# Rebalancing the softmax-maximum and post-norm work across the vector, scalar and GpSimd engines, with a deeper first-pass lead and reordered loads and schedule

A Trainium2 kernel in raw Bass, reviewed for correctness before it was run.

## The reference

~~~python
import numpy as np
import jax
import jax.numpy as jnp
def _softmax(x, axis=-1):
    return jax.nn.softmax(x, axis=axis)
def _gelu(x):
    return jax.nn.gelu(x, approximate=True)
def _silu(x):
    return jax.nn.silu(x)
def _sigmoid(x):
    return jax.nn.sigmoid(x)
def _layernorm(x, axis=-1, eps=1e-05):
    m = jnp.mean(x, axis=axis, keepdims=True)
    v = jnp.var(x, axis=axis, keepdims=True)
    return (x - m) / jnp.sqrt(v + eps)
def _scatter_add(tgt, idx, src, axis=0):
    return tgt.at[idx].add(src)
def _segment_sum(src, seg, n):
    return jax.ops.segment_sum(src, seg, n)
kernel_name = 'mk_seq_postln_d1_jaxref_r8_b17c87'
def setup_inputs(seed: int=0):
    np.random.seed(seed)
    _w = jnp.asarray
    def _L0_attn_setup():
        import jax, jax.numpy as jnp
        import numpy as np
        B, N, D = (8, 128, 512)
        H = 8
        HEAD_DIM = D // H
        E = HEAD_DIM // H
        key = jax.random.key(seed)
        ks = jax.random.split(key, 7)
        s = 0.02
        return {'x': jax.random.normal(ks[0], (B, N, D), dtype=jnp.float32), 'Wqk_w': jax.random.normal(ks[1], (2 * HEAD_DIM, D), dtype=jnp.float32) * s, 'Wqk_b': jnp.zeros((2 * HEAD_DIM,), dtype=jnp.float32), 'Wv_w': jax.random.normal(ks[2], (HEAD_DIM, D), dtype=jnp.float32) * s, 'Wv_b': jnp.zeros((HEAD_DIM,), dtype=jnp.float32), 'Wo_w': jax.random.normal(ks[3], (D, HEAD_DIM), dtype=jnp.float32) * s, 'Wo_b': jnp.zeros((D,), dtype=jnp.float32)}
    _L0_attn_in = _L0_attn_setup()
    def _L0_ffn_setup():
        import jax, jax.numpy as jnp
        import numpy as np
        H = 512
        I = 1792
        G = 128
        def dequant(q, s, g=G):
            O, In = q.shape
            return (q.reshape(O, In // g, g).astype(s.dtype) * s[:, :, None]).reshape(O, In)
        key = jax.random.key(seed)
        ks = jax.random.split(key, 7)
        x = jax.random.normal(ks[0], (2, 256, H), dtype=jnp.float32)
        def mk_qlinear(kq, ksc, out_d, in_d):
            q = jax.random.randint(kq, (out_d, in_d), -8, 8, dtype=jnp.int32)
            s = jax.random.uniform(ksc, (out_d, in_d // G), dtype=jnp.float32, minval=0.005, maxval=0.02)
            return (q, s)
        gate_q, gate_s = mk_qlinear(ks[1], ks[2], I, H)
        up_q, up_s = mk_qlinear(ks[3], ks[4], I, H)
        down_q, down_s = mk_qlinear(ks[5], ks[6], H, I)
        return {'x': x, 'gate_q': gate_q, 'gate_s': gate_s, 'up_q': up_q, 'up_s': up_s, 'down_q': down_q, 'down_s': down_s}
    _L0_ffn_in = _L0_ffn_setup()
    _d = {'L0_attn_x': _L0_attn_in['x'], 'L0_attn_Wqk_w': _L0_attn_in['Wqk_w'], 'L0_attn_Wqk_b': _L0_attn_in['Wqk_b'], 'L0_attn_Wv_w': _L0_attn_in['Wv_w'], 'L0_attn_Wv_b': _L0_attn_in['Wv_b'], 'L0_attn_Wo_w': _L0_attn_in['Wo_w'], 'L0_attn_Wo_b': _L0_attn_in['Wo_b'], 'L0_ffn_gate_q': _L0_ffn_in['gate_q'], 'L0_ffn_gate_s': _L0_ffn_in['gate_s'], 'L0_ffn_up_q': _L0_ffn_in['up_q'], 'L0_ffn_up_s': _L0_ffn_in['up_s'], 'L0_ffn_down_q': _L0_ffn_in['down_q'], 'L0_ffn_down_s': _L0_ffn_in['down_s']}
    _x0 = _d['L0_attn_x']
    _d['L0_attn_x'] = jax.random.normal(jax.random.fold_in(jax.random.key(seed), 1), (2, 1024, 512), dtype=_x0.dtype)
    del _x0
    return _d
def reference(L0_attn_x, L0_attn_Wqk_w, L0_attn_Wqk_b, L0_attn_Wv_w, L0_attn_Wv_b, L0_attn_Wo_w, L0_attn_Wo_b, L0_ffn_gate_q, L0_ffn_gate_s, L0_ffn_up_q, L0_ffn_up_s, L0_ffn_down_q, L0_ffn_down_s):
    def _L0_attn_ref(x, Wqk_w, Wqk_b, Wv_w, Wv_b, Wo_w, Wo_b):
        import jax, jax.numpy as jnp
        import numpy as np
        B, N, D = (8, 128, 512)
        H = 8
        HEAD_DIM = D // H
        E = HEAD_DIM // H
        b, n, _ = x.shape
        qk = (x @ Wqk_w.T + Wqk_b).reshape(b, n, H, E, 2)
        q = jnp.transpose(qk[..., 0], (0, 2, 1, 3))
        k = jnp.transpose(qk[..., 1], (0, 2, 1, 3))
        v = (x @ Wv_w.T + Wv_b).reshape(b, n, H, E)
        v = jnp.transpose(v, (0, 2, 1, 3))
        scores = jnp.einsum('bhqd,bhkd->bhqk', q, k)
        attn = jax.nn.softmax(scores, axis=-1) / jnp.asarray(HEAD_DIM ** 0.5, x.dtype)
        out = jnp.einsum('bhsl,bhlv->bhsv', attn, v)
        out = jnp.transpose(out, (0, 2, 1, 3)).reshape(b, n, H * E)
        return out @ Wo_w.T + Wo_b
    def _L0_ffn_ref(x, gate_q, gate_s, up_q, up_s, down_q, down_s):
        import jax, jax.numpy as jnp
        import numpy as np
        H = 512
        I = 1792
        G = 128
        def dequant(q, s, g=G):
            O, In = q.shape
            return (q.reshape(O, In // g, g).astype(s.dtype) * s[:, :, None]).reshape(O, In)
        Wg = dequant(gate_q, gate_s)
        Wu = dequant(up_q, up_s)
        Wd = dequant(down_q, down_s)
        gate_score = jax.nn.silu(jnp.einsum('bsh,ih->bsi', x, Wg))
        intermediate = gate_score * jnp.einsum('bsh,ih->bsi', x, Wu)
        return jnp.einsum('bsi,hi->bsh', intermediate, Wd)
    x = L0_attn_x
    x = _layernorm(x + _L0_attn_ref(x, L0_attn_Wqk_w, L0_attn_Wqk_b, L0_attn_Wv_w, L0_attn_Wv_b, L0_attn_Wo_w, L0_attn_Wo_b), axis=-1)
    x = _layernorm(x + _L0_ffn_ref(x, L0_ffn_gate_q, L0_ffn_gate_s, L0_ffn_up_q, L0_ffn_up_s, L0_ffn_down_q, L0_ffn_down_s), axis=-1)
    return x
_drawn_inputs = setup_inputs
def setup_inputs(seed=0):
    import zlib
    import numpy as np
    out = dict(_drawn_inputs(seed))
    spreads = {'L0_attn_Wqk_b': (0.0, 0.8), 'L0_attn_Wv_b': (0.0, 0.8), 'L0_attn_Wo_b': (0.0, 0.1)}
    factors = {'L0_attn_Wqk_w': 8.0, 'L0_attn_Wv_w': 8.0, 'L0_attn_Wo_w': 8.0}
    for name, (base, spread) in spreads.items():
        noise = np.random.default_rng([zlib.crc32(name.encode()), seed]).standard_normal(out[name].shape)
        drawn = base * np.exp(spread * noise) if base else spread * noise
        out[name] = jnp.asarray(drawn.astype(out[name].dtype))
    for name, factor in factors.items():
        out[name] = (out[name] * factor).astype(out[name].dtype)
    return out
~~~

## The kernel before

This version passed the check below.

Parts that the change does not touch are left out, as marked.

~~~python
from contextlib import ExitStack
import numpy as np
import concourse.bass as bass
from concourse import mybir
ALU = mybir.AluOpType
ACT = mybir.ActivationFunctionType
F32 = mybir.dt.float32
F16 = mybir.dt.float16
I32 = mybir.dt.int32
AX = mybir.AxisListType
P = 128
B, N, D = 2, 1024, 512
T = B * N
H, E = 8, 8
HD = H * E
I = 1792
C = D // P
G = I // P
TB = 512
NB = T // TB
BT = TB // P
KT = N // P
KR = 96
TH = H // 2
ROWS = P // 2
MROW = 4 * E
PARTS = 4 * (1 + N // TB)
VC = 32
HG = 4
NG = H // HG
STEPS = NG * KT
ALL = NB * STEPS
FG = HG * BT * 2
FIRST = NB * NG * FG
AHEAD = FG + 8
TILES = NB * G
LAG = 3
NM = 6
HELD = 4
TINY = 2.0 ** -62
EPS = 1e-5
MINUS_ONES = float(np.array([0xBC00BC00], np.uint32).view(np.float32)[0])
def build(nc, x, xT, wqkT, bqk, wvT, bv, woT, gq, gs, uq, us, dq, ds, out):
    ctx = ExitStack()
    with ctx:
        def sb(name, shape, dt):
            return ctx.enter_context(nc.sbuf_tensor(name, shape, dt))
        def sem(name):
            return ctx.enter_context(nc.semaphore(name))
        stack = [sb(f"stack{b}", [P, 2 * TH * N], F16) for b in range(B)]
        qs = [stack[b][:, 0:TH * N].rearrange("p (k t n) -> p k t n", k=N // TB, t=TH) for b in range(B)]
        ks = [stack[b][:, TH * N:].rearrange("p (t n) -> p t n", t=TH) for b in range(B)]
# ... lines 53 to 107 left out
        ps = ctx.enter_context(nc.psum_tensor("ps", [P, 8, TB], F32))
        bank = [ps[:, k, :] for k in range(8)]
        AVB = 6
        VTB = (3, AVB)
        gbank, ubank = (bank[4], bank[7]), (bank[5], bank[6])
        RING = (4, 5, 7)
# ... lines 114 to 173 left out
        s_dr = [sem(f"down_group_scaled{c}") for c in range(C)]
        s_tf = sem("results_turned")
        s_tr = sem("results_added")
        s_res = sem("result_ready")
        s_out = sem("output_stored")
        block = ctx.enter_context(nc.Block())
        def ring_at(n):
            first = [("first", AHEAD + 4 * n + j, 0) for j in range(4) if AHEAD + 4 * n + j < FIRST]
            other = []
            f, r = divmod(n + 2, KT)
            if r == 0 and f < NB * NG:
                other.append(("M", f, 0))
            f, r = divmod(n - 9, KT)
            if r == 0 and 0 <= f:
                other.append(("avT", f, 0))
            u, r = divmod(n - STEPS, STEPS)
            if 0 <= u < NB - 1:
                if r == 2:
                    other.append(("attT", u, 0))
                if r in WO_AT:
                    other.append(("wo", u, WO_AT.index(r)))
            return first + other
        WO_AT = (4, 7, 10, 13)
        before = [("first", n, 0) for n in range(AHEAD)]
        before.insert(FG + 2, ("M", 0, 0))
        tail = [("avT", NB * NG - 1, 0), ("attT", NB - 1, 0)] + [("wo", NB - 1, k) for k in range(BT)]
        ring_order = before + [use for n in range(ALL) for use in ring_at(n)]
        BEFORE_TAIL = len(ring_order)
        ring_order = ring_order + tail
        ring_index = {use: i for i, use in enumerate(ring_order)}
        def ring_bank(*use):
            i = ring_index[use]
            return bank[RING[i % 3] if i < BEFORE_TAIL else (i - BEFORE_TAIL) % C]
        def ring_count(*use):
            return ring_index[use] + 1
        def reader(use):
            return "act" if use[0] in ("attT", "wo") else "dve"
        read_counts = []
        for i, use in enumerate(ring_order):
            read_counts.append(1 + sum(reader(other) == reader(use) for other in ring_order[:i]))
        def wait_read(engine, *use):
            engine.wait_ge(s_rr[reader(use)], read_counts[ring_index[use]])
        def wait_ring_read(engine, end):
            for name in ("dve", "act"):
                engine.wait_ge(s_rr[name], sum(reader(use) == name for use in ring_order[:end]))
        placed = [use for t in range(TH) for use in ((1, 0, t), (0, 0, t), (1, 1, t))] + [(0, 1, t) for t in range(TH)]
        PUT = (0, 1, AVB)
        def half_slots(kind, part):
            return slice(part, part + 3, 2) if kind == 0 else slice(2 * part, 2 * part + 2)
        def place_rows(engine, jj):
            for kind in range(2):
# ... lines 225 to 241 left out
        def slots_of_periods():
            slots, turns, t = {}, {}, 0
            ring = {0: [[tail[0]], [], [tail[1]], []], 1: [[use] for use in tail[2:6]]}
            for p in range(2 * TILES):
                slots[p] = [[("ring", *use) for use in uses] for uses in ring.get(p, [[]] * C)]
                if p < HELD or len(turns) == NB:
                    continue
                if t and t % G == 0 and t // G - 1 not in turns:
                    blk = t // G - 1
                    turns[blk] = p
                    slots[p] = [[], [("turn", blk, 0)], [("turn", blk, 1)], [("turn", blk, 2), ("turn", blk, 3)]]
                elif t < TILES and t + LAG <= p:
                    two = t + LAG < p and t % G < G - 1
                    downs = [("down", t + k, c) for k in range(1 + two) for c in range(C)]
                    slots[p] = [downs[k * (1 + two):(k + 1) * (1 + two)] for k in range(C)]
                    t += 1 + two
            return slots, turns
        slots, turns = slots_of_periods()
        PERIODS = max(p for p in slots if any(slots[p])) + 1
        def apply_by_dve(u):
            return u >= NB - 2
        def down_by_act(c):
            return c < C - 1
        @block.sync
        def _(sp):
            def load_xt(b):
                for k in range(2):
                    if b == 0 and k == 0:
                        sp.dma_start(wqk_s[:], wqkT).then_inc(s_wqk, 16)
                    for c in range(C):
                        q0 = (2 * b + k) * TB
                        sp.dma_start(xt[k][:, c, :], xT[c, :, q0:q0 + TB]).then_inc(s_xt[k][c], 16)
                    if b == 0 and k == 0:
                        sp.dma_start(bqk_s[:], bqk).then_inc(s_bqk, 16)
            load_xt(0)
            sp.dma_start(wv_s[:], wvT).then_inc(s_wv, 16)
            sp.dma_start(bv_s[:], bv).then_inc(s_wv, 16)
            sp.wait_ge(s_proj, 3)
            load_xt(1)
            sp.dma_start(wo_s[:], woT).then_inc(s_wo, 16)
            def max_rows(f):
                u, g = divmod(f, NG)
                sp.wait_ge(s_rr["dve"], read_counts[ring_index["M", f, 0]])
                sp.wait_ge(s_rf, ring_count("first", (f + 1) * FG - 1, 0))
                b, k = divmod(u, N // TB)
                for jj in range(2):
                    r = ROWS * jj + MROW
                    sp.dma_start(qs[b][r:r + 3, k, 2 * g:2 * g + 2, :],
                                 mrows[6 * BT * jj:6 * BT * (jj + 1), f % 2, :]).then_inc(s_mld[g], 16)
            max_rows(0)
            sp.dma_start(gs_s[:], gs).then_inc(s_sc, 16)
            sp.dma_start(us_s[:], us).then_inc(s_sc, 16)
            sp.dma_start(ds_s[:], ds).then_inc(s_sc, 16)
            sp.wait_ge(s_low, 3)
            sp.wait_ge(s_fill, 6)
            place_rows(sp, 1)
            max_rows(1)
            sp.dma_start(x1[:, 0:8, :], x[0:8].rearrange("t p n -> p t n")).then_inc(s_x[0], 16)
            max_rows(2)
            max_rows(3)
            for jj in range(2):
                sp.wait_ge(s_stk1[jj], 16 * PARTS)
            sp.wait_ge(s_vt, B)
            sp.dma_start(x1[:, 8:16, :], x[8:16].rearrange("t p n -> p t n")).then_inc(s_x[1], 16)
            def turn_x1(u):
                for t in range(BT):
                    sp.wait_ge(s_lo, BT * u + t + 1)
                    if u >= 2 and t == 0:
                        sp.wait_ge(s_av, (u - 1) * 2 * STEPS)
                    sp.dma_start_transpose(x1t[u][:, t, :, :], split[:, t, :, :].rearrange("p s d -> p (s d)"))\
                        .then_inc(s_x1t[u], 16)
            for f in range(4, NB * NG):
                max_rows(f)
                if f in (4, 6, 7):
                    turn_x1((4, 6, 7).index(f))
            turn_x1(NB - 1)
            for blk in range(NB - 1):
                sp.wait_ge(s_res, BT * (blk + 1))
                sp.dma_start(out[blk * BT:(blk + 1) * BT].rearrange("t p n -> p t n"),
                             x1[:, blk * BT:(blk + 1) * BT, :]).then_inc(s_out, 16)
            for t in range(T // P - BT, T // P):
                sp.wait_ge(s_res, t + 1)
                sp.dma_start(out[t], x1[:, t, :]).then_inc(s_out, 16)
            sp.wait_ge(s_out, 16 * (NB - 1 + BT))
        @block.gpsimd
        def _(pool):
            nc.gpsimd.memset(ident[:], 0.0).then_inc(s_id, 1)
            pool.wait_ge(s_id, 1)
            nc.gpsimd.affine_select(out=ident[:], in_=ident[:], compare_op=ALU.not_equal, fill=1.0, base=0,
                                    pattern=[[-1, P]], channel_multiplier=1).then_inc(s_id, 1)
            nc.gpsimd.memset(kbias[:], 0.0).then_inc(s_fill, 1)
            nc.gpsimd.memset(onerow[:], 1.0).then_inc(s_pick, 1)
            nc.gpsimd.memset(pick[:].bitcast(F32), 0.0).then_inc(s_pick, 1)
            pool.wait_ge(s_fill, 1)
            pool.wait_ge(s_pick, 2)
            pool.wait_ge(s_id, 2)
            for kind in range(2):
                for part in range(2):
                    for t in range(TH):
                        own = pick[:, kind, part, t, :].rearrange("p (j s e) -> p j s e", j=2, e=E)
                        src = ident[:, kind * HD:(kind + 1) * HD].rearrange("p (j e t) -> p j e t", j=2, t=TH)
                        nc.gpsimd.tensor_copy(own[:, :, half_slots(kind, part), :],
                                              src[:, :, :, t].unsqueeze(2).to_broadcast([P, 2, 2, E])).then_inc(s_pick, 1)
            pool.wait_ge(s_pick, 18)
            nc.gpsimd.tensor_copy(ident16[:], ident[:]).then_inc(s_id, 1)
            pool.wait_ge(s_id, 3)
            for jj in range(2):
                r = ROWS * jj + MROW
                nc.gpsimd.memset(kbias[r:r + 3, :], -1.0).then_inc(s_fill, 1)
            pool.wait_ge(s_fill, 3)
            nc.gpsimd.memset(stack[1][:].bitcast(F32), 0.0).then_inc(s_fill, 1)
            pool.wait_ge(s_fill, 4)
            for jj in range(2):
                r = ROWS * jj + MROW
                nc.gpsimd.memset(stack[1][r:r + 3, TH * N:].bitcast(F32), MINUS_ONES).then_inc(s_fill, 1)
            def inverse(n, tiles=slice(0, BT)):
                pool.wait_ge(s_st, n + 1)
                nc.gpsimd.tensor_scalar(veps[:, tiles], mv[:, tiles, 1], EPS, None, ALU.add).then_inc(s_ve, 1)
                pool.wait_ge(s_ve, n + 1)
                nc.gpsimd.tensor_tensor(rstd[:, tiles], veps[:, tiles], mhalf[:, tiles], ALU.pow).then_inc(s_rstd, 1)
            for c in range(C):
                pool.wait_ge(s_xt[1][c], 32)
            for c in range(C):
                pool.dma_start(wg[:, c, :], gq[c]).then_inc(s_gu, 16)
                pool.dma_start(wu[:, c, :], uq[c]).then_inc(s_gu, 16)
            pool.wait_ge(s_high, 4)
            pool.wait_ge(s_fill, 6)
            pool.wait_ge(s_put, len(placed))
            nc.gpsimd.tensor_tensor(low, qkf, high, ALU.subtract).then_inc(s_low, 1)
            pool.wait_ge(s_low, 3)
            place_rows(pool, 0)
            for g in range(0, G, G // 2):
                pool.dma_start(wd[:, g:g + G // 2, :], dq[g:g + G // 2].rearrange("g p n -> p g n"))\
                    .then_inc(s_dq, 16)
            def x1_parts(u, t):
                n = BT * u + t
                pool.wait_ge(s_x1, n + 1)
                if u and t == 0:
                    pool.wait_ge(s_x1t[u - 1], 16 * BT)
                nc.gpsimd.tensor_copy(split[:, t, 0, :], x1[:, n, :]).then_inc(s_hi, 1)
                pool.wait_ge(s_hi, n + 1)
                nc.gpsimd.tensor_tensor(split[:, t, 1, :], x1[:, n, :], split[:, t, 0, :], ALU.subtract)\
                  .then_inc(s_lo, 1)
            def apply(n, done, tiles=range(BT)):
                pool.wait_ge(s_rstd, n + 1)
                for t in tiles:
                    x1_t = x1[:, (n % NB) * BT + t, :]
                    nc.gpsimd.tensor_scalar(x1_t, x1_t, mv[:, t, 0:1], rstd[:, t:t + 1], ALU.subtract, ALU.mult)\
                      .then_inc(done, 1)
            def add_attention(u, t):
                n = BT * u + t
                if t == 0:
                    pool.wait_ge(s_x[u * TB // N], 16)
                wait_read(pool, "wo", u, t)
                nc.gpsimd.tensor_tensor(x1[:, n, :], wob[:, t, :], x1[:, n, :], ALU.add).then_inc(s_add, 1)
            for u in range(NB - 1):
                for t in range(BT):
                    add_attention(u, t)
                inverse(u)
                if not apply_by_dve(u):
                    apply(u, s_x1)
                    for t in range(BT):
                        x1_parts(u, t)
            def inner_parts(t):
                pool.wait_ge(s_us[t % 2], C * (t // 2 + 1))
                if t >= NM:
                    pool.wait_ge(s_df[C - 1], t - NM + 1)
                nc.gpsimd.tensor_copy(mparts[:, 0, t % NM, :], sg[t % 2]).then_inc(s_mh, 1)
                pool.wait_ge(s_mh, t + 1)
                nc.gpsimd.tensor_tensor(mparts[:, 1, t % NM, :], sg[t % 2], mparts[:, 0, t % NM, :], ALU.subtract)\
                  .then_inc(s_ml, 1)
            for t in range(BT):
                add_attention(NB - 1, t)
            for p in range(PERIODS):
                if 2 <= p < TILES + 2:
                    inner_parts(p - 2)
                if 5 <= p < 5 + BT:
                    x1_parts(NB - 2, p - 5)
                if p == 10:
                    inverse(NB - 1)
                if 11 <= p < 11 + BT:
                    x1_parts(NB - 1, p - 11)
                for blk in range(NB - 1):
                    if p == turns[blk] + 3:
                        inverse(NB + blk)
                    if turns[blk] + 3 <= p < turns[blk] + 3 + BT:
                        apply(NB + blk, s_res, [p - turns[blk] - 3])
            for k in range(BT):
                inverse(2 * NB - 1 + k, slice(k, k + 1))
        @block.scalar
        def _(act):
            def project_qk(b):
                for k in range(2):
                    act.wait_ge(s_proj, 3 * b + k + 1)
                    if b and k == 0:
                        act.wait_ge(s_low, 2)
                    nc.scalar.activation(qkf[:, k * TB:(k + 1) * TB], bank[k], ACT.Identity, bias=bqk_s[:])\
# ... lines 439 to 446 left out
            def high_parts(b):
                act.wait_ge(s_unit, 3 * b + 3)
                if b:
                    act.wait_ge(s_put, len(placed))
                for k in range(2):
                    cols = slice(k * TB, (k + 1) * TB)
                    if b:
                        nc.scalar.activation(qkf[:, cols], qkf[:, cols], ACT.Copy, scale=unit[:, b:b + 1])\
                          .then_inc(s_scaled, 1)
                        act.wait_ge(s_scaled, k + 1)
                        nc.scalar.activation(high[:, cols], qkf[:, cols], ACT.Copy).then_inc(s_high, 1)
                    else:
                        nc.scalar.activation(high[:, cols], qkf[:, cols], ACT.Copy, scale=unit[:, b:b + 1])\
                          .then_inc(s_high, 1)
            def keep(n):
# ... lines 462 to 466 left out
                else:
                    nc.scalar.activation(qs[0][:, k, t, :], bank[PUT[n % 3]], ACT.Copy).then_inc(s_kept, 1)
            def exps(n):
                for pair in range(2):
# ... lines 471 to 473 left out
                        act.wait_ge(s_av, n - 1)
                    nc.scalar.activation(pbuf[:, pi % 4, :].rearrange("p (a n) -> p a n", a=2),
                                         ps[:, 2 * (pi % 2):2 * (pi % 2) + 2, :], ACT.Exp,
                                         scale=gamma[:, n // (ALL // B):n // (ALL // B) + 1]).then_inc(s_exp, 1)
            def av_out(f):
                act.wait_ge(s_av, (f + 1) * KT)
                if f >= 2:
                    act.wait_ge(s_rf, ring_count("avT", f - 2, 0))
                nc.scalar.activation(avt[:, f % 2, :], bank[AVB], ACT.Copy).then_inc(s_ave, 1)
            def wo_out(u, t):
                act.wait_ge(s_rf, ring_count("wo", u, t))
                if u:
                    act.wait_ge(s_add, BT * (u - 1) + t + 1)
                nc.scalar.activation(wob[:, t, :], ring_bank("wo", u, t), ACT.Copy).then_inc(s_rr["act"], 1)
            def att_out(u):
                act.wait_ge(s_rf, ring_count("attT", u, 0))
                nc.scalar.activation(attT[:], ring_bank("attT", u, 0)[0:KR, :], ACT.Copy).then_inc(s_rr["act"], 1)
            def ring_use(kind, u, k):
                if kind == "attT":
                    att_out(u)
                if kind == "wo":
                    wo_out(u, k)
            act.wait_ge(s_const, 1)
            nc.scalar.activation(warm[:], mhalf[:, 0:1], ACT.Identity)
            act.wait_ge(s_bqk, 16)
            project_qk(0)
            high_parts(0)
            act.wait_ge(s_fill, 3)
            for n in range(3):
                keep(n)
            project_v(0)
            for n in range(3, len(placed)):
                keep(n)
            project_qk(1)
            project_v(1)
            high_parts(1)
            for n in range(ALL):
                exps(n)
                if n and n % KT == 0:
                    av_out(n // KT - 1)
                for use in ring_at(n):
                    ring_use(*use)
            av_out(NB * NG - 1)
            act.wait_ge(s_ratio, 2)
            act.wait_ge(s_av, ALL)
            def scale_gate(t, c):
                act.wait_ge(s_gf[t % 2], C * (t // 2) + c + 1)
                nc.scalar.activation(gbank[t % 2], gbank[t % 2], ACT.Copy, scale=gr[:, t % G, c:c + 1])\
                  .then_inc(s_gs[t % 2], 1)
            def silu(t):
# ... lines 524 to 528 left out
            def down_out(t, c):
# ... lines 530 to 533 left out
                else:
                    dst, scl = y[:, blk % 2, c, :], ds_s[:, c, i:i + 1]
                    if blk >= 2:
                        act.wait_ge(s_tf, BT * (blk - 1))
                nc.scalar.activation(dst, bank[c], ACT.Copy, scale=scl).then_inc(s_dr[c], 1)
            def slot(p, k):
                for what, *args in slots[p][k]:
# ... lines 541 to 558 left out
        def _(pe):
            def projections(b):
                def qk(k, c):
                    pe.wait_ge(s_xt[k][c], 16 * (b + 1))
                    if b and c == 0:
                        pe.wait_ge(s_projr, 3 * b)
                        pe.wait_ge(s_kept, len(placed))
                    mm = nc.tensor.matmul(bank[k], wqk_s[:, c, :], xt[k][:, c, :], start=(c == 0), stop=(c == C - 1))
                    if c == C - 1:
# ... lines 568 to 594 left out
                return [(qk, k, c) for k in range(2) for c in range(C)] + [(v, 0), (v, 1), (turn_tops,), (v, 2), (v, 3),
                                                                           (cast_scales,), (vt,)]
            def put(n):
                kind, k, t = placed[n]
                if n == 0:
# ... lines 600 to 608 left out
            def first_pass(n):
# ... lines 610 to 612 left out
                if b == 0 and qt == 0 and jj == 0:
                    pe.wait_ge(s_kept, 3 * t + 2 + half if k == 0 else 3 * TH + t + 1)
                elif n == 2 * H * BT * 2:
                    for half1 in s_stk1:
                        pe.wait_ge(half1, 16 * PARTS)
                rows = slice(ROWS * jj, ROWS * (jj + 1))
                nc.tensor.matmul(ring_bank("first", n, 0), qs[b][rows, k, t, qt * P:(qt + 1) * P],
                                 ks[b][rows, t, half * TB:(half + 1) * TB], start=True, stop=True).then_inc(s_rf, 1)
            def ring_use(kind, u, k):
                i = ring_index[kind, u, k]
# ... lines 623 to 632 left out
                if kind == "M":
                    pe.wait_ge(s_mrow, u + 1)
                    mm = nc.tensor.transpose(dst[0:3 * HG * BT, :].bitcast(F16)[:, 0:P], mp[:, u % 2, :], ident16[:])
                elif kind == "avT":
# ... lines 637 to 639 left out
                elif kind == "attT":
                    wait_read(pe, "avT", NG * u + 1, 0)
                    for t in range(BT):
                        mm = nc.tensor.transpose(dst[0:KR, t * P:(t + 1) * P], att[:, t, :], ident[:])
                else:
                    if k == 0:
                        pe.wait_ge(s_wo, 16)
                        wait_read(pe, "attT", u, 0)
                    mm = nc.tensor.matmul(dst, attT[:, k * P:(k + 1) * P], wo_s[:], start=True, stop=True)
                mm.then_inc(s_rf, 1)
            def scores(n, pair):
                u, s = divmod(n, STEPS)
# ... lines 652 to 654 left out
                if kt == 0 and pair == 0:
                    pe.wait_ge(s_mld[g], 16 * 2 * (u + 1))
                if pi >= 2:
                    pe.wait_ge(s_exp, pi - 1)
# ... lines 659 to 668 left out
            def av(n):
# ... lines 670 to 675 left out
                if kt == 0 and n:
                    pe.wait_ge(s_ave, n // KT)
                for j in range(HG):
                    mm = nc.tensor.matmul(bank[AVB][j * VC:(j + 1) * VC, :], vst[b][:, kt, g * HG + j, :],
                                          pbuf[:, (2 * n + j // 2) % 4, (j % 2) * TB:(j % 2 + 1) * TB],
                                          start=(kt == 0), stop=(kt == KT - 1))
                mm.then_inc(s_av, 1)
            def piece(p):
                p[0](*p[1:])
            pe.wait_ge(s_still, 1)
            for _ in range(10):
                nc.tensor.matmul(bank[7], still[:, 0:P], still[:], start=True, stop=True)
            pe.wait_ge(s_wqk, 16)
            pieces = projections(0)
            turn_v = pieces.pop()
            for n, p in enumerate(pieces):
                if n == 2 * C:
                    pe.wait_ge(s_wv, 32)
                piece(p)
            for n in range(2):
                put(n)
            later = [(put, n) for n in range(2, 6)] + [turn_v] + [(put, n) for n in range(6, len(placed))]
            later += projections(1)
            for n, use in enumerate(before):
                ring_use(*use)
                if n % 2:
                    for _ in range(2 if len(later) > 15 else 1):
                        piece(later.pop(0))
            for p in later:
                piece(p)
            for n in range(ALL):
                uses = ring_at(n)
                early = 2 if uses and uses[0][0] == "first" else 0
                scores(n, 0)
                for use in uses[0:early]:
                    ring_use(*use)
                scores(n, 1)
                for use in uses[early:]:
                    ring_use(*use)
                if n:
                    av(n - 1)
            av(ALL - 1)
            def gate(t, c):
                blk, i = divmod(t, G)
                if t >= 2 or c:
                    pe.wait_ge(s_gs[t % 2], C * (t // 2) + c)
# ... lines 722 to 725 left out
            def up(t, c):
# ... lines 727 to 729 left out
                elif t == 1:
                    pe.wait_ge(s_ave, NB * NG)
                for a in range(2):
                    mm = nc.tensor.matmul(ubank[t % 2], wu[:, c, i * P:(i + 1) * P], x1v[blk][:, a, c, :, :],
                                          start=(c == 0 and a == 0), stop=(a == 1), skip_group_check=True)
                mm.then_inc(s_uf[t % 2], 1)
            def down(t, c):
# ... lines 737 to 739 left out
                if t == 0 and c == 0:
                    pe.wait_ge(s_dq, 32)
                    wait_ring_read(pe, len(ring_order))
                if t:
                    pe.wait_ge(s_dr[c], t)
# ... lines 745 to 777 left out
        def _(dve):
# ... lines 779 to 793 left out
            def scale_row(b):
# ... lines 795 to 805 left out
                nc.vector.tensor_tensor(row[:, 6:7], row[:, 2:3], row[:, 3:4], ALU.mult).then_inc(s_row, 1)
            def place_scales(b):
                dve.wait_ge(s_cast, b + 1)
                for kind in range(2):
# ... lines 810 to 812 left out
            def low_parts():
                dve.wait_ge(s_unit, 3)
                for k in range(2):
                    cols = slice(k * TB, (k + 1) * TB)
                    dve.wait_ge(s_high, k + 1)
                    nc.vector.scalar_tensor_tensor(out=low[:, cols], in0=qkf[:, cols], scalar=unit[:, 0:1],
                                                   in1=high[:, cols], op0=ALU.mult, op1=ALU.subtract).then_inc(s_low, 1)
            def place_v(b):
                dve.wait_ge(s_vt, b + 1)
# ... lines 822 to 824 left out
            def reduce(n):
                u, g, tt, qt, half, jj = first_unit(n)
                f, qh = NG * u + g, (2 * jj + tt) * BT + qt
                dve.wait_ge(s_rf, ring_count("first", n, 0))
                nc.vector.tensor_reduce(mxh[:, f % 2, qh, half:half + 1], ring_bank("first", n, 0), AX.X, ALU.max)\
                  .then_inc(s_rr["dve"], 1)
            def combine(f):
                wait_read(dve, "first", (f + 1) * FG - 1, 0)
                if f >= 2:
                    dve.wait_ge(s_rf, ring_count("M", f - 2, 0))
                nc.vector.tensor_tensor(mx[:, f % 2, :], mxh[:, f % 2, :, 0], mxh[:, f % 2, :, 1], ALU.max)\
                  .then_inc(s_mxc, 1)
                part = [mp[:, f % 2, :].rearrange("p (j i q) -> p i j q", j=2, i=3)[:, i, :, :] for i in range(3)]
                top = mx[:, f % 2, :].rearrange("p (j q) -> p j q", j=2)
                rest = mres[:].rearrange("p (j q) -> p j q", j=2)
                dve.wait_ge(s_mxc, f + 1)
                nc.vector.tensor_copy(part[0], top).then_inc(s_msp, 1)
                dve.wait_ge(s_msp, 3 * f + 1)
                nc.vector.tensor_tensor(rest, top, part[0], ALU.subtract).then_inc(s_msp, 1)
                dve.wait_ge(s_msp, 3 * f + 2)
                nc.vector.tensor_copy(part[1], rest).then_inc(s_msp, 1)
                dve.wait_ge(s_msp, 3 * f + 3)
                nc.vector.tensor_tensor(part[2], rest, part[1], ALU.subtract).then_inc(s_mrow, 1)
            def max_out(f):
                dve.wait_ge(s_rf, ring_count("M", f, 0))
                if f >= 2:
                    dve.wait_ge(s_mld[f % NG], 16 * 2 * (f // NG))
                nc.vector.tensor_copy(mrows[:, f % 2, :], ring_bank("M", f, 0)[0:3 * HG * BT, :].bitcast(F16)[:, 0:P])\
                  .then_inc(s_rr["dve"], 1)
            def normalise(f):
                dve.wait_ge(s_rf, ring_count("avT", f, 0))
                g = f % NG
                src = ring_bank("avT", f, 0).rearrange("p (t h v) -> p t h v", t=BT, h=HG)
                nc.vector.reciprocal(rec[:], src[:, :, :, E]).then_inc(s_rec, 1)
                dve.wait_ge(s_rec, f + 1)
                dst = att[:, :, g * HG * E:(g + 1) * HG * E].rearrange("p t (h e) -> p t h e", h=HG)
                nc.vector.tensor_tensor(dst, src[:, :, :, 0:E], rec[:].unsqueeze(3).to_broadcast([P, BT, HG, E]),
                                        ALU.mult).then_inc(s_rr["dve"], 1)
            def attention_stats(u, t):
                dve.wait_ge(s_add, BT * u + t + 1)
                nc.vector.bn_stats(st[:, t, :], x1[:, u * BT + t, :]).then_inc(s_bn, 1)
            def mean_variance(n):
                dve.wait_ge(s_bn, BT * (n + 1))
                if n > NB:
                    dve.wait_ge(s_res, BT * (n - NB))
                elif n:
                    dve.wait_ge(s_x1, BT * n)
                for t in range(BT):
                    op = nc.vector.bn_aggr(mv[:, t, :], st[:, t, :])
                op.then_inc(s_st, 1)
            def apply(u, tiles=range(BT)):
                dve.wait_ge(s_rstd, u + 1)
                for t in tiles:
                    x1_t = x1[:, u * BT + t, :]
                    nc.vector.tensor_scalar(x1_t, x1_t, mv[:, t, 0:1], rstd[:, t:t + 1], ALU.subtract, ALU.mult)\
                      .then_inc(s_x1, 1)
            def scale_ratios():
                dve.wait_ge(s_sc, 48)
# ... lines 883 to 895 left out
            row_maxima(0)
            scale_row(0)
            place_scales(0)
            low_parts()
            def ring_use(kind, u, k):
                if kind == "first":
                    reduce(u)
                    if (u + 1) % FG == 0:
                        combine(u // FG)
                elif kind == "M":
                    max_out(u)
                elif kind == "avT":
                    normalise(u)
            for n, use in enumerate(before):
                ring_use(*use)
                if n == 7:
                    place_v(0)
                if n == 32:
                    row_maxima(1)
                if n == AHEAD - 2:
                    scale_row(1)
            place_scales(1)
            for n in range(ALL):
                for use in ring_at(n):
                    ring_use(*use)
                if n == 0:
                    place_v(1)
                if n > STEPS and n % STEPS >= 14:
                    for k in range(2):
                        attention_stats(n // STEPS - 1, 2 * (n % STEPS - 14) + k)
                if n > STEPS and n % STEPS == 15:
                    mean_variance(n // STEPS - 1)
                if n == STEPS:
                    scale_ratios()
            def scale_up(t, c):
                dve.wait_ge(s_uf[t % 2], C * (t // 2) + c + 1)
                if t == 0 and c == 0:
                    dve.wait_ge(s_ratio, 2)
                nc.vector.tensor_scalar(ubank[t % 2], ubank[t % 2], ur[:, t % G, c:c + 1], None, ALU.mult)\
                  .then_inc(s_us[t % 2], 1)
            def product(t):
# ... lines 937 to 950 left out
            def add_result(blk, k):
                n = BT * blk + k
                dve.wait_ge(s_tf, n + 1)
                nc.vector.tensor_tensor(x1[:, n, :], bank[k], x1[:, n, :], ALU.add).then_inc(s_tr, 1)
            def result_stats(blk, k):
                n = BT * blk + k
                dve.wait_ge(s_tr, n + 1)
                nc.vector.bn_stats(st[:, k, :], x1[:, n, :]).then_inc(s_bn, 1)
            def slot(p, k):
                for what, *args in slots[p][k]:
                    if what == "ring":
                        ring_use(*args)
                    elif what == "down" and not down_by_act(args[1]):
                        down_out(*args)
                    elif what == "turn" and args[0] < NB - 1:
                        add_result(*args)
            for p in range(PERIODS):
                slot(p, 0)
                if p < TILES:
                    scale_up(p, 0)
                if 1 <= p <= TILES:
                    scale_up(p - 1, 2)
                slot(p, 1)
                if p in (3, 4):
                    for k in range(2):
                        attention_stats(NB - 1, 2 * (p - 3) + k)
                if 5 <= p < 5 + BT:
                    apply(NB - 2, [p - 5])
                if p == 9:
                    mean_variance(NB - 1)
                if 11 <= p < 11 + BT:
                    apply(NB - 1, [p - 11])
                for blk in range(NB - 1):
                    if p in (turns[blk] + 1, turns[blk] + 2):
                        for k in range(2):
                            result_stats(blk, 2 * (p - turns[blk] - 1) + k)
                    if p == turns[blk] + 2:
                        mean_variance(NB + blk)
                slot(p, 2)
                if p < TILES:
                    scale_up(p, 1)
# ... lines 992 to 1006 left out
def kernel(L0_attn_x, L0_attn_Wqk_w, L0_attn_Wqk_b, L0_attn_Wv_w, L0_attn_Wv_b, L0_attn_Wo_w, L0_attn_Wo_b,
# ... lines 1008 to 1035 left out
    args = [nc.dram_tensor(name, a.shape, mybir.dt.from_np(a.dtype), kind="ExternalInput").ap()
            for name, a in arrays.items()]
    out = nc.dram_tensor("out", (T // P, P, D), F32, kind="ExternalOutput").ap()
# ... lines 1039 to 1042 left out
~~~

## The change

The change takes work off the vector engine during the attention phase. The three-way fp16 split of the row maxima moves to GpSimd, and the copy of the turned maxima out of PSUM moves to the scalar engine. The first pass runs 44 score tiles ahead instead of 40, so each maximum after the first is turned one step earlier. Projection pieces are spread more evenly between first-pass matmuls. The layernorm work of blocks 1 to 3 moves into the FFN periods on a regular six-period spacing, and the first residual load is issued earlier.

~~~diff
--- before.py
+++ after.py
@@ -31,9 +31,9 @@
 STEPS = NG * KT
 ALL = NB * STEPS
 FG = HG * BT * 2
 FIRST = NB * NG * FG
-AHEAD = FG + 8
+AHEAD = FG + 12
 TILES = NB * G
 LAG = 3
 NM = 6
 HELD = 4
@@ -179,9 +179,9 @@
         block = ctx.enter_context(nc.Block())
         def ring_at(n):
             first = [("first", AHEAD + 4 * n + j, 0) for j in range(4) if AHEAD + 4 * n + j < FIRST]
             other = []
-            f, r = divmod(n + 2, KT)
+            f, r = divmod(n + 3, KT)
             if r == 0 and f < NB * NG:
                 other.append(("M", f, 0))
             f, r = divmod(n - 9, KT)
             if r == 0 and 0 <= f:
@@ -192,11 +192,11 @@
                     other.append(("attT", u, 0))
                 if r in WO_AT:
                     other.append(("wo", u, WO_AT.index(r)))
             return first + other
-        WO_AT = (4, 7, 10, 13)
+        WO_AT = (4, 6, 7, 8)
         before = [("first", n, 0) for n in range(AHEAD)]
-        before.insert(FG + 2, ("M", 0, 0))
+        before.insert(FG + 4, ("M", 0, 0))
         tail = [("avT", NB * NG - 1, 0), ("attT", NB - 1, 0)] + [("wo", NB - 1, k) for k in range(BT)]
         ring_order = before + [use for n in range(ALL) for use in ring_at(n)]
         BEFORE_TAIL = len(ring_order)
         ring_order = ring_order + tail
@@ -206,9 +206,9 @@
             return bank[RING[i % 3] if i < BEFORE_TAIL else (i - BEFORE_TAIL) % C]
         def ring_count(*use):
             return ring_index[use] + 1
         def reader(use):
-            return "act" if use[0] in ("attT", "wo") else "dve"
+            return "act" if use[0] in ("attT", "wo", "M") else "dve"
         read_counts = []
         for i, use in enumerate(ring_order):
             read_counts.append(1 + sum(reader(other) == reader(use) for other in ring_order[:i]))
         def wait_read(engine, *use):
@@ -258,9 +258,9 @@
             return slots, turns
         slots, turns = slots_of_periods()
         PERIODS = max(p for p in slots if any(slots[p])) + 1
         def apply_by_dve(u):
-            return u >= NB - 2
+            return u >= 1
         def down_by_act(c):
             return c < C - 1
         @block.sync
         def _(sp):
@@ -280,9 +280,9 @@
             load_xt(1)
             sp.dma_start(wo_s[:], woT).then_inc(s_wo, 16)
             def max_rows(f):
                 u, g = divmod(f, NG)
-                sp.wait_ge(s_rr["dve"], read_counts[ring_index["M", f, 0]])
+                sp.wait_ge(s_rr["act"], read_counts[ring_index["M", f, 0]])
                 sp.wait_ge(s_rf, ring_count("first", (f + 1) * FG - 1, 0))
                 b, k = divmod(u, N // TB)
                 for jj in range(2):
                     r = ROWS * jj + MROW
@@ -291,13 +291,13 @@
             max_rows(0)
             sp.dma_start(gs_s[:], gs).then_inc(s_sc, 16)
             sp.dma_start(us_s[:], us).then_inc(s_sc, 16)
             sp.dma_start(ds_s[:], ds).then_inc(s_sc, 16)
+            sp.dma_start(x1[:, 0:8, :], x[0:8].rearrange("t p n -> p t n")).then_inc(s_x[0], 16)
             sp.wait_ge(s_low, 3)
             sp.wait_ge(s_fill, 6)
             place_rows(sp, 1)
             max_rows(1)
-            sp.dma_start(x1[:, 0:8, :], x[0:8].rearrange("t p n -> p t n")).then_inc(s_x[0], 16)
             max_rows(2)
             max_rows(3)
             for jj in range(2):
                 sp.wait_ge(s_stk1[jj], 16 * PARTS)
@@ -311,11 +311,12 @@
                     sp.dma_start_transpose(x1t[u][:, t, :, :], split[:, t, :, :].rearrange("p s d -> p (s d)"))\
                         .then_inc(s_x1t[u], 16)
             for f in range(4, NB * NG):
                 max_rows(f)
-                if f in (4, 6, 7):
-                    turn_x1((4, 6, 7).index(f))
-            turn_x1(NB - 1)
+                if f == 5:
+                    turn_x1(0)
+            for u in range(1, NB):
+                turn_x1(u)
             for blk in range(NB - 1):
                 sp.wait_ge(s_res, BT * (blk + 1))
                 sp.dma_start(out[blk * BT:(blk + 1) * BT].rearrange("t p n -> p t n"),
                              x1[:, blk * BT:(blk + 1) * BT, :]).then_inc(s_out, 16)
@@ -363,10 +364,23 @@
                 pool.wait_ge(s_xt[1][c], 32)
             for c in range(C):
                 pool.dma_start(wg[:, c, :], gq[c]).then_inc(s_gu, 16)
                 pool.dma_start(wu[:, c, :], uq[c]).then_inc(s_gu, 16)
+            def split_max(f):
+                part = [mp[:, f % 2, :].rearrange("p (j i q) -> p i j q", j=2, i=3)[:, i, :, :] for i in range(3)]
+                top = mx[:, f % 2, :].rearrange("p (j q) -> p j q", j=2)
+                rest = mres[:].rearrange("p (j q) -> p j q", j=2)
+                pool.wait_ge(s_mxc, f + 1)
+                nc.gpsimd.tensor_copy(part[0], top).then_inc(s_msp, 1)
+                pool.wait_ge(s_msp, 3 * f + 1)
+                nc.gpsimd.tensor_tensor(rest, top, part[0], ALU.subtract).then_inc(s_msp, 1)
+                pool.wait_ge(s_msp, 3 * f + 2)
+                nc.gpsimd.tensor_copy(part[1], rest).then_inc(s_msp, 1)
+                pool.wait_ge(s_msp, 3 * f + 3)
+                nc.gpsimd.tensor_tensor(part[2], rest, part[1], ALU.subtract).then_inc(s_mrow, 1)
+            pool.wait_ge(s_fill, 6)
+            split_max(0)
             pool.wait_ge(s_high, 4)
-            pool.wait_ge(s_fill, 6)
             pool.wait_ge(s_put, len(placed))
             nc.gpsimd.tensor_tensor(low, qkf, high, ALU.subtract).then_inc(s_low, 1)
             pool.wait_ge(s_low, 3)
             place_rows(pool, 0)
@@ -393,16 +407,19 @@
                 if t == 0:
                     pool.wait_ge(s_x[u * TB // N], 16)
                 wait_read(pool, "wo", u, t)
                 nc.gpsimd.tensor_tensor(x1[:, n, :], wob[:, t, :], x1[:, n, :], ALU.add).then_inc(s_add, 1)
-            for u in range(NB - 1):
-                for t in range(BT):
-                    add_attention(u, t)
-                inverse(u)
-                if not apply_by_dve(u):
-                    apply(u, s_x1)
+            for f in range(1, NB * NG):
+                split_max(f)
+                u, odd = divmod(f - 3, 2)
+                if f >= 3 and odd == 0:
                     for t in range(BT):
-                        x1_parts(u, t)
+                        add_attention(u, t)
+                if f == 4:
+                    inverse(0)
+                    apply(0, s_x1)
+                    for t in range(BT):
+                        x1_parts(0, t)
             def inner_parts(t):
                 pool.wait_ge(s_us[t % 2], C * (t // 2 + 1))
                 if t >= NM:
                     pool.wait_ge(s_df[C - 1], t - NM + 1)
@@ -414,14 +431,13 @@
                 add_attention(NB - 1, t)
             for p in range(PERIODS):
                 if 2 <= p < TILES + 2:
                     inner_parts(p - 2)
-                if 5 <= p < 5 + BT:
-                    x1_parts(NB - 2, p - 5)
-                if p == 10:
-                    inverse(NB - 1)
-                if 11 <= p < 11 + BT:
-                    x1_parts(NB - 1, p - 11)
+                for u in range(1, NB):
+                    if p == 6 * u - 4:
+                        inverse(u)
+                    if 6 * u - 3 <= p < 6 * u - 3 + BT:
+                        x1_parts(u, p - 6 * u + 3)
                 for blk in range(NB - 1):
                     if p == turns[blk] + 3:
                         inverse(NB + blk)
                     if turns[blk] + 3 <= p < turns[blk] + 3 + BT:
@@ -479,8 +495,14 @@
                 act.wait_ge(s_av, (f + 1) * KT)
                 if f >= 2:
                     act.wait_ge(s_rf, ring_count("avT", f - 2, 0))
                 nc.scalar.activation(avt[:, f % 2, :], bank[AVB], ACT.Copy).then_inc(s_ave, 1)
+            def max_out(f):
+                act.wait_ge(s_rf, ring_count("M", f, 0))
+                if f >= 2:
+                    act.wait_ge(s_mld[f % NG], 16 * 2 * (f // NG))
+                nc.scalar.activation(mrows[:, f % 2, :], ring_bank("M", f, 0)[0:3 * HG * BT, :].bitcast(F16)[:, 0:P],
+                                     ACT.Copy).then_inc(s_rr["act"], 1)
             def wo_out(u, t):
                 act.wait_ge(s_rf, ring_count("wo", u, t))
                 if u:
                     act.wait_ge(s_add, BT * (u - 1) + t + 1)
@@ -492,8 +514,10 @@
                 if kind == "attT":
                     att_out(u)
                 if kind == "wo":
                     wo_out(u, k)
+                if kind == "M":
+                    max_out(u)
             act.wait_ge(s_const, 1)
             nc.scalar.activation(warm[:], mhalf[:, 0:1], ACT.Identity)
             act.wait_ge(s_bqk, 16)
             project_qk(0)
@@ -504,8 +528,9 @@
             project_v(0)
             for n in range(3, len(placed)):
                 keep(n)
             project_qk(1)
+            max_out(0)
             project_v(1)
             high_parts(1)
             for n in range(ALL):
                 exps(n)
@@ -691,19 +716,17 @@
             for n, p in enumerate(pieces):
                 if n == 2 * C:
                     pe.wait_ge(s_wv, 32)
                 piece(p)
-            for n in range(2):
+            for n in range(3):
                 put(n)
-            later = [(put, n) for n in range(2, 6)] + [turn_v] + [(put, n) for n in range(6, len(placed))]
+            later = [(put, n) for n in range(3, 6)] + [turn_v] + [(put, n) for n in range(6, len(placed))]
+            closely = len(later)
             later += projections(1)
             for n, use in enumerate(before):
                 ring_use(*use)
-                if n % 2:
-                    for _ in range(2 if len(later) > 15 else 1):
-                        piece(later.pop(0))
-            for p in later:
-                piece(p)
+                if later and (n < closely or n % 2):
+                    piece(later.pop(0))
             for n in range(ALL):
                 uses = ring_at(n)
                 early = 2 if uses and uses[0][0] == "first" else 0
                 scores(n, 0)
@@ -833,25 +856,8 @@
                 if f >= 2:
                     dve.wait_ge(s_rf, ring_count("M", f - 2, 0))
                 nc.vector.tensor_tensor(mx[:, f % 2, :], mxh[:, f % 2, :, 0], mxh[:, f % 2, :, 1], ALU.max)\
                   .then_inc(s_mxc, 1)
-                part = [mp[:, f % 2, :].rearrange("p (j i q) -> p i j q", j=2, i=3)[:, i, :, :] for i in range(3)]
-                top = mx[:, f % 2, :].rearrange("p (j q) -> p j q", j=2)
-                rest = mres[:].rearrange("p (j q) -> p j q", j=2)
-                dve.wait_ge(s_mxc, f + 1)
-                nc.vector.tensor_copy(part[0], top).then_inc(s_msp, 1)
-                dve.wait_ge(s_msp, 3 * f + 1)
-                nc.vector.tensor_tensor(rest, top, part[0], ALU.subtract).then_inc(s_msp, 1)
-                dve.wait_ge(s_msp, 3 * f + 2)
-                nc.vector.tensor_copy(part[1], rest).then_inc(s_msp, 1)
-                dve.wait_ge(s_msp, 3 * f + 3)
-                nc.vector.tensor_tensor(part[2], rest, part[1], ALU.subtract).then_inc(s_mrow, 1)
-            def max_out(f):
-                dve.wait_ge(s_rf, ring_count("M", f, 0))
-                if f >= 2:
-                    dve.wait_ge(s_mld[f % NG], 16 * 2 * (f // NG))
-                nc.vector.tensor_copy(mrows[:, f % 2, :], ring_bank("M", f, 0)[0:3 * HG * BT, :].bitcast(F16)[:, 0:P])\
-                  .then_inc(s_rr["dve"], 1)
             def normalise(f):
                 dve.wait_ge(s_rf, ring_count("avT", f, 0))
                 g = f % NG
                 src = ring_bank("avT", f, 0).rearrange("p (t h v) -> p t h v", t=BT, h=HG)
@@ -901,31 +907,30 @@
                 if kind == "first":
                     reduce(u)
                     if (u + 1) % FG == 0:
                         combine(u // FG)
-                elif kind == "M":
-                    max_out(u)
                 elif kind == "avT":
                     normalise(u)
             for n, use in enumerate(before):
                 ring_use(*use)
                 if n == 7:
                     place_v(0)
                 if n == 32:
                     row_maxima(1)
-                if n == AHEAD - 2:
+                if n == 38:
                     scale_row(1)
-            place_scales(1)
+                if n == 43:
+                    place_scales(1)
             for n in range(ALL):
                 for use in ring_at(n):
                     ring_use(*use)
                 if n == 0:
                     place_v(1)
-                if n > STEPS and n % STEPS >= 14:
+                if n in (STEPS + 9, STEPS + 10):
                     for k in range(2):
-                        attention_stats(n // STEPS - 1, 2 * (n % STEPS - 14) + k)
-                if n > STEPS and n % STEPS == 15:
-                    mean_variance(n // STEPS - 1)
+                        attention_stats(0, 2 * (n - STEPS - 9) + k)
+                if n == STEPS + 10:
+                    mean_variance(0)
                 if n == STEPS:
                     scale_ratios()
             def scale_up(t, c):
                 dve.wait_ge(s_uf[t % 2], C * (t // 2) + c + 1)
@@ -970,17 +975,16 @@
                     scale_up(p, 0)
                 if 1 <= p <= TILES:
                     scale_up(p - 1, 2)
                 slot(p, 1)
-                if p in (3, 4):
-                    for k in range(2):
-                        attention_stats(NB - 1, 2 * (p - 3) + k)
-                if 5 <= p < 5 + BT:
-                    apply(NB - 2, [p - 5])
-                if p == 9:
-                    mean_variance(NB - 1)
-                if 11 <= p < 11 + BT:
-                    apply(NB - 1, [p - 11])
+                for u in range(1, NB):
+                    if p in (6 * u - 6, 6 * u - 5):
+                        for k in range(2):
+                            attention_stats(u, 2 * (p - 6 * u + 6) + k)
+                    if p == 6 * u - 5:
+                        mean_variance(u)
+                    if 6 * u - 3 <= p < 6 * u - 3 + BT:
+                        apply(u, [p - 6 * u + 3])
                 for blk in range(NB - 1):
                     if p in (turns[blk] + 1, turns[blk] + 2):
                         for k in range(2):
                             result_stats(blk, 2 * (p - turns[blk] - 1) + k)
~~~

## The check

The check is the build for the chip, then a run in the instruction-level simulator with its race detector on. The run must end, and the outputs must be finite and agree with the reference within bounds. The ways it can end:

A. it passes
B. a data race: two accesses to the same memory (SBUF, PSUM or DRAM) that nothing orders, a PSUM bank conflict among them
C. a semaphore race: a wait that different increments can meet, or an increment or clear that is not ordered with a wait and can change what the wait sees
D. deadlock or hang: instructions wait on each other for ever, whether the build finds the cycle, the simulator stops, or the run times out
E. NaN or inf turns up in an output or on the way
F. wrong values: finite, but they differ from the reference by more than the check allows
G. a read of memory that was never written or still holds another tile's data, or an access out of bounds
H. the build refuses the kernel: no space, an operand or instruction that the hardware rules do not allow, or a check of the builder such as low-precision accumulation
I. the chip stops the program with an error

## The review, before the run

**Ring bookkeeping.** `AHEAD` is 44, so steps 0–52 carry exactly the remaining 212 first-pass uses. `divmod(n + 3, KT)` places M(1)..M(7) at n = 5, 13, …, 53. The last tile of group f is reduced at n = 8f−4, one step before M(f). `reader` now names `"act"` for M, and `read_counts`, `wait_read` and `wait_ring_read` all derive from it. ACT emits M(0), then M, attT and wo in ring order, so its counts match. `max_rows` waits on `s_rr["act"]` accordingly.

**mx, mxh, mp, mres (now shared by two engines).**
- `mx`: `combine(f)` waits for M(f−2) on `s_rf`. PE issued that after `s_mrow >= f-1`, so Pool has finished reading the slot.
- `mp`: Pool waits `s_mxc >= f+1`, which carries the same M(f−2) wait.
- `mres`: `combine(f)` follows first-pass tiles that PE issued after M(f−1), so the previous split has finished.
- `mxh`: DVE no longer waits on `s_mxc`. Group f+2 starts at n = 8f+5, after M(f) at n = 8f−3. Its `s_rf` wait therefore covers `combine(f)`.

**mrows.** ACT waits `s_mld[f % NG] >= 32*(f//NG)` before reuse, the same guard as before. ACT may read fp16 from PSUM at aligned addresses (the Trainium skill, "PSUM — Partial Sum Buffer"). Pool already does the same mixed fp32/fp16 copy and subtract in `x1_parts`.

**Prologue deadlock.**
- `later` holds 14 close pieces and 15 projection pieces. Pops at n = 0..13 and at odd n = 15..43 consume all 29, so dropping the final drain loses nothing.
- `turn_tops` falls at n = 35 and needs `row_maxima(1)`, which DVE runs at n = 32. That needs only ACT `project_qk(1)`, which precedes `max_out(0)`.
- M(0) at index 36 needs `split_max(0)`, and hence `combine(0)` at n = 31. Pool's earlier waits, on `s_xt` and its own `s_id`, `s_pick` and `s_fill`, are independent of it.
- Index 39 reuses M(0)'s bank after ACT's read. `cast_scales` at 41 follows `scale_row(1)` at 38 and precedes `place_scales(1)` at 43.

**Main loop.** Pool's order is split 3, add 0, split 4, normalise 0, split 5, add 1, split 6, split 7, add 2. wo(0) ends at n = 24, before M(4) at 29. `mean_variance(0)` is at n = 26, before M(5) at 37. wo(1) ends at n = 40, before M(6) at 45. No cycle appears.

**FFN periods.**
- `inverse(u)` is at p = 2, 8, 14 and DVE `apply(u)` starts at p = 3, 9, 15, the one-period lag the old u = 3 path used.
- `mean_variance(u)` waits `s_x1 >= 4u`, which protects `mv` and `rstd`.
- All applies end at p = 18. `turns[0]` is 17, and `mean_variance(4)` at p = 19 waits `s_x1 >= 16`.
- Blocks 1, 2 and 3 need `x1t` at p = 14, 28 and 42. Their splits end at p = 6, 12 and 18.
- `split` reuse waits on `s_x1t[u-1]`.
- `s_x1` takes Pool's four increments, then DVE's. `inverse(1)` orders the two.

**Least trusted place.** The load into `x1[:, 0:8, :]` now precedes `sp.wait_ge(s_low, 3)`. The allocations are not shown. The `x1[:, 8:16]` load waits on `s_stk1` and `s_vt`, which suggests that half holds scratch. If `xt` lived in the first half, v-projection pieces at n = 37 and 39 could still read it after `max_rows(0)` releases. The first-half load never had an explicit wait of that kind, so it is probably unaliased. Hidden waits in `put`, `scores` and `av` are a smaller doubt.

**Numerics.** Same split and same copies on other engines; no operand changes.

A 80%, B 9%, C 1%, D 4%, E 1%, F 2%, G 1%, H 1%, I 1%.

Forecast: A

## The result

The version passed the check. It also gave the right result on a Trainium2 chip.

## An earlier try

An earlier version of this change deadlocked:

~~~text
DeadlockException: Deadlock detected!
simulate(): machine quiescent with 49 timeline(s) still parked — deadlock:
  core 0 I-2386: parked on DeviceAcquire { device: Engine { engine: PE, component: WAIT_STAGE }, role: OTHER, parts: DeviceParts { mask: 65535, mode: 0 } }
  core 0 I-2386: parked on SemWait { wait: SyncWait { sync_type: semaphore, id: 142, ant_name: Some("ring_read_by_act"), wait_mode: sem_ge_imm, wait_value: Some(1), wait_reg: None }, receive_overhead_ns: 29 }
  core 0 I-2387: parked on DeviceAcquire { device: Engine { engine: PE, component: WAIT_STAGE }, role: OTHER, parts: DeviceParts { mask: 65535, mode: 0 } }
  core 0 I-2388: parked on DeviceAcquire { device: Engine { engine: PE, component: WAIT_STAGE }, role: OTHER, parts: DeviceParts { mask: 65535, mode: 0 } }
  core 0 I-238: parked on SemWait { wait: SyncWait { sync_type: semaphore, id: 134, ant_name: Some("qk_high_ready"), wait_mode: sem_ge_imm, wait_value: Some(4), wait_reg: None }, receive_overhead_ns: 8 }
  core 0 I-2390: parked on DeviceAcquire { device: Engine { engine: PE, component: WAIT_STAGE }, role: OTHER, parts: DeviceParts { mask: 65535, mode: 0 } }
[cut]
~~~

From that version to this one:

~~~diff
--- before.py
+++ after.py
@@ -523,18 +523,19 @@
             project_qk(0)
             high_parts(0)
             act.wait_ge(s_fill, 3)
             for n in range(3):
                 keep(n)
             project_v(0)
             for n in range(3, len(placed)):
                 keep(n)
             project_qk(1)
+            max_out(0)
             project_v(1)
             high_parts(1)
             for n in range(ALL):
                 exps(n)
                 if n and n % KT == 0:
                     av_out(n // KT - 1)
                 for use in ring_at(n):
                     ring_use(*use)
             av_out(NB * NG - 1)
~~~

## Which parts matter

Each of these was run through the same check:

- the change without its part at lines 210 to 295 (from `return "act" if use[0] in ("attT", "wo") else "dve"`) of the kernel before: failed with a data race ("PsumBankConflict: PSUM bank conflict (core 0): PE WRITE(ps) and the earlier Activation READ(ps) both use PSUM bank 4, partitions 0-31, and nothing orders them: the earlier instruction is Activation instruction #25 and engine PE is only synchronized with Activation instructions through #24. Two engines may not access one 2048-byte PSUM bank within the same 32-partition quadrant at the same time, reads included and whether or not their bytes overlap (here partitions 0-47 on Activation and 0-127 on PE): the bank is one single-ported RAM per partition and th")
- the change without its part at lines 299 to 404 (from `sp.dma_start(x1[:, 0:8, :], x[0:8].rearrange("t p n -> p t n")).then_i`) of the kernel before: deadlocked ("DeadlockException: Deadlock detected! / simulate(): machine quiescent with 53 timeline(s) still parked — deadlock: /   core 0 I-231: parked on SemWait { wait: SyncWait { sync_type: semaphore, id: 134, ant_name: Some("qk_high_ready"), wait_mode: sem_ge_imm, wait_value: Some(4), wait_reg: None }, receive_overhead_ns: 8 }")
- the change without its part at lines 508 to 853 (from `project_v(1)`) of the kernel before: failed with a data race ("RaceCondition: Single-core race (core 0) / WRITE(mp) without proper synchronization with prior op WRITE(mp) which is DVE instruction #56, but this WRITE is only synchronized with DVE instructions through #55. / Prior Instruction I-5964 : DVE TensorCopy wait:S[maxima_combined]>=1 out=[dt.float16@mp_set:[[96, 128], [24, 2], [1, 8]]] in=[dt.float32@mx_set:[[32, 128], [1, 16]]]  update:S[maxima_split]++1")

## Why

**M(0) and the ACT read count.** In `before`, `FG + 4` puts `("M", 0, 0)` at index 36, so its bank is `RING[0]`, bank 4. The next use of that bank is index 39. `reader` makes M an ACT use and M(0) is the first of them, so its read count is 1.

ACT never loops over `before`. Only the explicit `max_out(0)` supplies that first increment, and the earlier try lacked exactly that line. There, PE parked on `ring_read_by_act` with wait value 1.

In PE's code this wait precedes the rest of `before` and the loop over `ALL`. On ACT, `project_qk(1)`, `project_v(1)` and `high_parts(1)` come first. The first M read is then M(1) at n = 5, behind its wait on `s_rf`. PE therefore waited for an ACT read that itself needed a PE instruction further on. Pool's parked wait, `qk_high_ready` at 4, follows: `high_parts(1)` supplies the last two of those counts. The exact line of the PE wait is left out; index 39 is inferred from the ring.

**Where `max_out(0)` stands.** It follows `project_qk(1)`. Counting the pops, `turn_tops` is at n = 35, before M(0), and the last v piece is popped at n = 39, after the bank is used again. One place earlier would probably hold DVE's `row_maxima(1)` and then `turn_tops`. One place later would probably leave ACT waiting for that v piece. Neither was run, and the bodies are partly left out.

**Counts must follow the reader.** Moving the copy but leaving M as a `"dve"` use raced. The tool reports an ACT read of partitions 0-47 of bank 4 against a PE write. Of ACT's ring reads only M covers 48 rows (`3 * HG * BT`).

If PE's reuse wait follows `wait_read`, M(0)'s count would be 37 on the DVE semaphore. DVE's 37th first-pass reduction can meet that while ACT is still reading. The part left out also held the `max_rows` wait, `apply_by_dve` and the new place of the x1 load, so it does not test them singly.

**One owner for the split.**
- With the part that holds Pool's split left out (it also held SP's removal of the old x1 load and the new `turn_x1` order), the run deadlocked. DVE no longer splits, so nothing raises `s_mrow`, and M(0) waits for `s_mrow` at 1.
- With the ACT/PE/DVE part left out, DVE still split as well. The race on `mp` names a TensorCopy waiting `maxima_combined` at 1, which is f = 0.

**Reuse of the split's buffers.** `combine(f)` waits for M(f−2) before it rewrites `mx`. Pool's `pool.wait_ge(s_mxc, f + 1)` carries that order on to `mp`. For `mres`, `combine(f)` needs tiles that PE issued after M(f−1), and PE had waited for `s_mrow` by then. The three `s_msp` waits order Pool's own steps.

**Pool's new order.** `split_max(0)` stands before `pool.wait_ge(s_high, 4)`. After that wait it would close a cycle, since `s_high` reaches 4 only after PE work beyond M(0) (not run). Later, wo(0) ends at n = 24, before M(4) at 29 needs `split_max(4)`. Likewise wo(1) ends at n = 40, before M(6) at 45.

**FFN periods.** Block 3's apply ends at p = 18. `turns[0]` counts out to 17, so `mean_variance(4)` is at p = 19 and waits for `s_x1` at 16.

**Not settled.** No run isolates the six-period spacing, the new `WO_AT`, the respread projection pieces or the early x1 load. They are covered only by the whole version's pass with the race detector on and its right result on a chip. Any gain in speed is not shown.

## On a chip

This version is reported to have given the right result on a Trainium2 chip, so the simulator pass is not the only evidence; how many runs or timings that covered is not shown. One property that matters on silicon is the order between ACT's reads and PE's writes of a bank. The Trainium skill's page "PSUM — Partial Sum Buffer" says such a collision is not arbitrated and that colliding reads mostly return wrong data.

## The review in hindsight

The forecast was right. The deciding step was "ACT emits M(0), then M, attT and wo in ring order, so its counts match", together with "Index 39 reuses M(0)'s bank after ACT's read". The earlier try shows that this one emission separates a pass from a deadlock. The prologue count (29 pieces, `turn_tops` at 35, `cast_scales` at 41) was the other necessary piece, because it supports that PE can reach M(0) and then get through the rest of the prologue.

There is one weak argument. The review named the x1 load as least trusted and leaned on "The first-half load never had an explicit wait of that kind, so it is probably unaliased". In the kernel before, that load stood after `sp.wait_ge(s_low, 3)`, `sp.wait_ge(s_fill, 6)` and `max_rows(1)` in SP's program order. The absence of a wait of its own proved little. The pass shows that the early load did no harm in the check; whether that memory is shared is not shown, since the allocations are left out, so the doubt itself was fair.

The place where `max_out(0)` stands on ACT deserved more of the distrust. It sits between two calls that depend on PE pieces on either side of M(0).

## What to carry to other kernels

When the reader of a shared PSUM ring moves to another engine, check that the new engine emits every use, prologue uses included, and that every wait's count moves with it. The runs here show a missing emission as a deadlock and an unmoved count as a bank conflict. When a chain of steps moves between engines, check that exactly one engine performs it: with none the run deadlocked, and with two it raced on the shared buffer. For a read added to a prologue, place it against the producer's order item by item.
